# Cross attention: the probability-times-value product moved from a three-pass split to one fp32 matmul, with its buffers, semaphores and piece hand-off reworked

A Trainium2 kernel in raw Bass, reviewed for correctness before it was run.

## The reference

~~~python
import numpy as np
import jax
import jax.numpy as jnp
def _softmax(x, axis=-1):
    return jax.nn.softmax(x, axis=axis)
def _gelu(x):
    return jax.nn.gelu(x, approximate=True)
def _silu(x):
    return jax.nn.silu(x)
def _sigmoid(x):
    return jax.nn.sigmoid(x)
def _layernorm(x, axis=-1, eps=1e-05):
    m = jnp.mean(x, axis=axis, keepdims=True)
    v = jnp.var(x, axis=axis, keepdims=True)
    return (x - m) / jnp.sqrt(v + eps)
def _scatter_add(tgt, idx, src, axis=0):
    return tgt.at[idx].add(src)
def _segment_sum(src, seg, n):
    return jax.ops.segment_sum(src, seg, n)
kernel_name = 'mk_perceiver_d1_seqx_r4_db39cf'
def setup_inputs(seed: int=0):
    np.random.seed(seed)
    _w = jnp.asarray
    def _rec_inputs():
        import jax
        import jax.numpy as jnp
        _rk = jax.random.key(seed)
        x = -0.0005207 + 1.001 * jax.random.normal(jax.random.fold_in(_rk, 1), (1, 256, 1024), jnp.float32)
        _lenS = 256 - jax.random.randint(jax.random.fold_in(_rk, 7), (1,), 0, max(1, 256 // 4) + 1, jnp.int32)
        _lenS2 = 4096 - jax.random.randint(jax.random.fold_in(_rk, 8), (1,), 0, max(1, 4096 // 4) + 1, jnp.int32)
        _ctx_4096P = jax.random.normal(jax.random.fold_in(_rk, 11), (1, 16, 1024), jnp.float32)
        _ctx_4096c = jax.random.dirichlet(jax.random.fold_in(_rk, 511), 0.3 * jnp.ones((16,), jnp.float32), (1, 4096))
        _ctx_4096t = jnp.einsum('bsk,bkd->bsd', _ctx_4096c, _ctx_4096P)
        _ctx_4096t = _ctx_4096t * jax.lax.rsqrt(jnp.mean(jnp.square(_ctx_4096t)) + 1e-12) * 0.953939
        ctx_4096 = -0.00010331 + 0.999899 * (_ctx_4096t + 0.3 * jax.random.normal(jax.random.fold_in(_rk, 611), (1, 4096, 1024), jnp.float32))
        return (x, ctx_4096)
    x, ctx_4096 = _rec_inputs()
    def _L0_xattn_setup():
        import jax, jax.numpy as jnp
        import numpy as np
        import math
        HIDDEN = 1024
        N_HEADS = 32
        HEAD_DIM = 128
        N_KV_HEADS = 4
        N_GROUPS = N_HEADS // N_KV_HEADS
        key = jax.random.key(seed)
        ks = jax.random.split(key, 6)
        B, NL, S = (8, 64, 1024)
        latents = jax.random.normal(ks[0], (B, NL, HIDDEN), dtype=jnp.float32)
        context = jax.random.normal(ks[1], (B, S, HIDDEN), dtype=jnp.float32)
        scale = 1.0 / math.sqrt(HIDDEN)
        Wq = jax.random.normal(ks[2], (HIDDEN, N_HEADS * HEAD_DIM), dtype=jnp.float32) * scale
        Wk = jax.random.normal(ks[3], (HIDDEN, N_KV_HEADS * HEAD_DIM), dtype=jnp.float32) * scale
        Wv = jax.random.normal(ks[4], (HIDDEN, N_KV_HEADS * HEAD_DIM), dtype=jnp.float32) * scale
        Wo = jax.random.normal(ks[5], (N_HEADS * HEAD_DIM, HIDDEN), dtype=jnp.float32) * scale
        return {'latents': latents, 'context': context, 'Wq': Wq, 'Wk': Wk, 'Wv': Wv, 'Wo': Wo}
    _L0_xattn_all = _L0_xattn_setup()
    _L0_xattn_in = {k: v for k, v in _L0_xattn_all.items() if k in ('Wq', 'Wk', 'Wv', 'Wo')}
    del _L0_xattn_all
    def _L0_attn_setup():
        import jax, jax.numpy as jnp
        import numpy as np
        BATCH, SEQ, HIDDEN = (2, 1024, 1024)
        HEADS, HEAD_DIM, BLOCK = (32, 128, 64)
        LAYER_IDX, N_LAYERS = (1, 32)
        EPS = 1e-05
        def _decays():
            base = 1.0 / 2.0 ** (8.0 / HEADS)
            exponent = jnp.arange(HEADS, dtype=jnp.float32) + 1.0
            factor = 1.0 - LAYER_IDX / (N_LAYERS - 1 + 1e-05) + 1e-05
            slope = (base ** exponent * factor)[:, None, None]
            r = jnp.arange(BLOCK, dtype=jnp.float32) + 1.0
            q_decay = jnp.exp(-slope * r[:, None])
            k_decay = jnp.exp(-slope * (BLOCK - r)[:, None])
            diff = r[:, None] - r[None, :]
            diag = slope[None] * diff[None, None]
            diag = jnp.where(diag >= 0, -diag, -jnp.inf)
            diag_decay = jnp.exp(diag)
            block_decay = jnp.exp(-slope * BLOCK)
            return (q_decay, k_decay, diag_decay, block_decay)
        key = jax.random.key(seed)
        ks = jax.random.split(key, 5)
        s = 0.02
        return {'hidden_states': jax.random.normal(ks[0], (BATCH, SEQ, HIDDEN), jnp.float32), 'qkv_w': jax.random.normal(ks[1], (3 * HEADS * HEAD_DIM, HIDDEN), jnp.float32) * s, 'out_w': jax.random.normal(ks[2], (HIDDEN, HEADS * HEAD_DIM), jnp.float32) * s, 'gate_w': jax.random.normal(ks[3], (HEADS * HEAD_DIM, HIDDEN), jnp.float32) * s, 'norm_w': jnp.ones((HEADS * HEAD_DIM,), jnp.float32)}
    _L0_attn_all = _L0_attn_setup()
    _L0_attn_in = {k: v for k, v in _L0_attn_all.items() if k in ('qkv_w', 'out_w', 'gate_w', 'norm_w')}
    del _L0_attn_all
    def _L0_ffn_setup():
        import jax, jax.numpy as jnp
        import numpy as np
        LORA_R = 16
        SCALE = 16.0 / np.sqrt(16.0)
        NUM_EXPERTS = 4
        TOP_K = 2
        IN_F = 1024
        OUT_F = 1024
        key = jax.random.key(seed)
        k_x, k_a, k_b, k_r = jax.random.split(key, 4)
        x = jax.random.normal(k_x, (2, 512, IN_F), dtype=jnp.float32)
        A = jax.random.normal(k_a, (NUM_EXPERTS, LORA_R, IN_F), dtype=jnp.float32) * (1.0 / np.sqrt(IN_F))
        B = jax.random.normal(k_b, (NUM_EXPERTS, OUT_F, LORA_R), dtype=jnp.float32) * 0.02
        Wr = jax.random.normal(k_r, (NUM_EXPERTS, IN_F), dtype=jnp.float32) * 0.02
        return {'x': x, 'A': A, 'B': B, 'Wr': Wr}
    _L0_ffn_all = _L0_ffn_setup()
    _L0_ffn_in = {k: v for k, v in _L0_ffn_all.items() if k in ('A', 'B', 'Wr')}
    del _L0_ffn_all
    return {'x': x, 'ctx_4096': ctx_4096, 'L0_xattn_Wq': _L0_xattn_in['Wq'], 'L0_xattn_Wk': _L0_xattn_in['Wk'], 'L0_xattn_Wv': _L0_xattn_in['Wv'], 'L0_xattn_Wo': _L0_xattn_in['Wo'], 'L0_attn_qkv_w': _L0_attn_in['qkv_w'], 'L0_attn_out_w': _L0_attn_in['out_w'], 'L0_attn_gate_w': _L0_attn_in['gate_w'], 'L0_attn_norm_w': _L0_attn_in['norm_w'], 'L0_ffn_A': _L0_ffn_in['A'], 'L0_ffn_B': _L0_ffn_in['B'], 'L0_ffn_Wr': _L0_ffn_in['Wr']}
def reference(x, ctx_4096, L0_xattn_Wq, L0_xattn_Wk, L0_xattn_Wv, L0_xattn_Wo, L0_attn_qkv_w, L0_attn_out_w, L0_attn_gate_w, L0_attn_norm_w, L0_ffn_A, L0_ffn_B, L0_ffn_Wr):
    import jax
    import jax.numpy as jnp
    def _L0_xattn_ref(latents, context, Wq, Wk, Wv, Wo):
        import jax, jax.numpy as jnp
        import numpy as np
        import math
        HIDDEN = 1024
        N_HEADS = 32
        HEAD_DIM = 128
        N_KV_HEADS = 4
        N_GROUPS = N_HEADS // N_KV_HEADS
        b, q_len, _ = latents.shape
        kv_len = q_len + context.shape[1]
        hidden_states = jnp.concatenate([context, latents], axis=1)
        q = (latents @ Wq).reshape(b, q_len, N_KV_HEADS, N_GROUPS, HEAD_DIM)
        k = (hidden_states @ Wk).reshape(b, kv_len, N_KV_HEADS, HEAD_DIM)
        v = (hidden_states @ Wv).reshape(b, kv_len, N_KV_HEADS, HEAD_DIM)
        scale = 1.0 / math.sqrt(HEAD_DIM)
        scores = jnp.einsum('bqhgd,bkhd->bhgqk', q, k) * scale
        attn = jax.nn.softmax(scores.astype(jnp.float32), axis=-1).astype(q.dtype)
        out = jnp.einsum('bhgqk,bkhd->bqhgd', attn, v)
        out = out.reshape(b, q_len, N_HEADS * HEAD_DIM)
        return out @ Wo
    def _L0_attn_ref(hidden_states, qkv_w, out_w, gate_w, norm_w):
        import jax, jax.numpy as jnp
        import numpy as np
        BATCH, SEQ, HIDDEN = (2, 1024, 1024)
        HEADS, HEAD_DIM, BLOCK = (32, 128, 64)
        LAYER_IDX, N_LAYERS = (1, 32)
        EPS = 1e-05
        def _decays():
            base = 1.0 / 2.0 ** (8.0 / HEADS)
            exponent = jnp.arange(HEADS, dtype=jnp.float32) + 1.0
            factor = 1.0 - LAYER_IDX / (N_LAYERS - 1 + 1e-05) + 1e-05
            slope = (base ** exponent * factor)[:, None, None]
            r = jnp.arange(BLOCK, dtype=jnp.float32) + 1.0
            q_decay = jnp.exp(-slope * r[:, None])
            k_decay = jnp.exp(-slope * (BLOCK - r)[:, None])
            diff = r[:, None] - r[None, :]
            diag = slope[None] * diff[None, None]
            diag = jnp.where(diag >= 0, -diag, -jnp.inf)
            diag_decay = jnp.exp(diag)
            block_decay = jnp.exp(-slope * BLOCK)
            return (q_decay, k_decay, diag_decay, block_decay)
        b, s, _ = hidden_states.shape
        h, d, bs = (HEADS, HEAD_DIM, BLOCK)
        nb = s // bs
        q_decay, k_decay, diag_decay, block_decay = _decays()
        qkv = jax.nn.silu(hidden_states @ qkv_w.T)
        qkv = qkv.reshape(b, s, h, 3, d)
        q = jnp.moveaxis(qkv[:, :, :, 0], 2, 1)
        k = jnp.moveaxis(qkv[:, :, :, 1], 2, 1)
        v = jnp.moveaxis(qkv[:, :, :, 2], 2, 1)
        def to_blocks(x):
            return jnp.moveaxis(x.reshape(b, h, nb, bs, d), 2, 0)
        qb, kb, vb = (to_blocks(q), to_blocks(k), to_blocks(v))
        def step(kv, blk):
            cq, ck, cv = blk
            scores = jnp.einsum('bhnd,bhmd->bhnm', cq, ck) * diag_decay
            intra = jnp.einsum('bhnm,bhmd->bhnd', scores, cv)
            inter = jnp.einsum('bhnd,bhde->bhne', cq * q_decay, kv)
            kv_next = kv * block_decay + jnp.einsum('bhnd,bhne->bhde', ck * k_decay, cv)
            return (kv_next, intra + inter)
        kv0 = jnp.zeros((b, h, d, d), hidden_states.dtype)
        _, out_blocks = jax.lax.scan(step, kv0, (qb, kb, vb))
        attn = jnp.moveaxis(out_blocks, 0, 2)
        attn = attn.reshape(b, h, s, d).transpose(0, 2, 1, 3).reshape(b, s, h * d)
        xf = attn.astype(jnp.float32)
        xf = xf * jax.lax.rsqrt(jnp.mean(xf * xf, axis=-1, keepdims=True) + EPS)
        normed = norm_w * xf.astype(attn.dtype)
        gate = jax.nn.sigmoid(hidden_states @ gate_w.T)
        return gate * normed @ out_w.T
    def _L0_ffn_ref(x, A, B, Wr):
        import jax, jax.numpy as jnp
        import numpy as np
        LORA_R = 16
        SCALE = 16.0 / np.sqrt(16.0)
        NUM_EXPERTS = 4
        TOP_K = 2
        IN_F = 1024
        OUT_F = 1024
        orig_shape = x.shape
        flat = x.reshape(-1, orig_shape[-1])
        logits = flat @ Wr.T
        topk_vals, topk_idx = jax.lax.top_k(logits, TOP_K)
        T = flat.shape[0]
        neg_inf = jnp.finfo(logits.dtype).min
        sparse = jnp.full_like(logits, neg_inf)
        rows = jnp.arange(T)[:, None]
        sparse = sparse.at[rows, topk_idx].set(topk_vals)
        gates = jax.nn.softmax(sparse, axis=-1)
        mid = jnp.einsum('tf,erf->ter', flat, A)
        all_deltas = jnp.einsum('ter,eor->teo', mid, B) * SCALE
        delta = jnp.sum(gates[:, :, None] * all_deltas, axis=1)
        return delta.reshape(*orig_shape[:-1], -1)
    x = x + _L0_xattn_ref(_layernorm(x, axis=-1), ctx_4096, L0_xattn_Wq, L0_xattn_Wk, L0_xattn_Wv, L0_xattn_Wo)
    x = x + _L0_attn_ref(_layernorm(x, axis=-1), L0_attn_qkv_w, L0_attn_out_w, L0_attn_gate_w, L0_attn_norm_w)
    x = x + _L0_ffn_ref(_layernorm(x, axis=-1), L0_ffn_A, L0_ffn_B, L0_ffn_Wr)
    return x
_drawn_inputs = setup_inputs
def setup_inputs(seed=0):
    import zlib
    import numpy as np
    out = dict(_drawn_inputs(seed))
    spreads = {'L0_attn_norm_w': (1.0, 0.2)}
    factors = {}
    for name, (base, spread) in spreads.items():
        noise = np.random.default_rng([zlib.crc32(name.encode()), seed]).standard_normal(out[name].shape)
        drawn = base * np.exp(spread * noise) if base else spread * noise
        out[name] = jnp.asarray(drawn.astype(out[name].dtype))
    for name, factor in factors.items():
        out[name] = (out[name] * factor).astype(out[name].dtype)
    return out
~~~

## The kernel before

This version passed the check below.

Parts that the change does not touch are left out, as marked.

~~~python
from contextlib import ExitStack
import numpy as np
import concourse.bass as bass
from concourse import mybir
F32 = mybir.dt.float32
F32R = mybir.dt.float32r
ALU = mybir.AluOpType
ACT = mybir.ActivationFunctionType
AX = mybir.AxisListType
P = 128
HIDDEN = 1024
KT = HIDDEN // P
TOK = 256
QT = TOK // P
CTX = 4096
KV = CTX + TOK
KVT = KV // P
HEADS = 32
D = 128
KVH = 4
GROUP = HEADS // KVH
SCALE = 1.0 / float(np.sqrt(D))
EPS = 1e-5
BANK = 512
CCHUNK = 512
NCHUNK = CTX // CCHUNK
EXPERTS = 4
PIECES = 4
PIECE = KV // PIECES
FIRST = 3
LORA = 16
ER = EXPERTS * LORA
class Alloc:
    def __init__(self, nc, ctx, prefix):
        self.nc, self.ctx, self.prefix = nc, ctx, prefix
    def sb(self, name, shape, dt=F32):
        return self.ctx.enter_context(self.nc.sbuf_tensor(self.prefix + name, shape, dt))
    def ps(self, name, shape, dt=F32):
        return self.ctx.enter_context(self.nc.psum_tensor(self.prefix + name, shape, dt))
    def sem(self, name):
        return self.ctx.enter_context(self.nc.semaphore(self.prefix + name))
# ... lines 42 to 47 left out
class Shared:
    def __init__(self, a):
# ... lines 50 to 57 left out
        self.first_weight = [carve(region, FIRST * PIECE, KT, D) for region in self.r]
def three_pass(pe, out, w_hi, w_lo, m_hi, m_lo, first, last):
    pe.matmul(out, w_hi, m_hi, start=first, stop=False)
    pe.matmul(out, w_hi, m_lo, start=False, stop=False)
# ... lines 62 to 65 left out
class LayerNorm:
# ... lines 67 to 90 left out
    def dve_rows(self, dve, t):
# ... lines 92 to 103 left out
        dve.tensor_scalar(self.h[:, t, :], self.x_sb[:, t, :], self.mv[:, t, 0:1], self.rstd[:, one],
                          ALU.subtract, ALU.mult).then_inc(self.h_ready, 1)
    def act_root(self, act, t):
        act.wait_ge(self.small[t], 4)
# ... lines 108 to 114 left out
    def act_hi(self, act):
        for b in range(KT // 2):
            act.wait_ge(self.turned_ready, b + 1)
            act.activation(self.hT_hi[:, 2 * b:2 * b + 2, :], self.turned[:, 2 * b:2 * b + 2, :],
                           ACT.Copy).then_inc(self.hi_ready, 1)
    def dve_lo(self, dve):
        for b in range(KT // 2):
            dve.wait_ge(self.hi_ready, b + 1)
            dve.tensor_tensor(self.hT_lo[:, 2 * b:2 * b + 2, :], self.turned[:, 2 * b:2 * b + 2, :],
                              f32(self.hT_hi[:, 2 * b:2 * b + 2, :]), ALU.subtract).then_inc(self.lo_ready, 1)
def project_keys_values(nc, x, ctxT, wk, wv, wq, x_sb, hT_hi, hT_lo, ident, kT_dram, v_dram, shared):
    with ExitStack() as ctx:
# ... lines 127 to 160 left out
        VT = CCHUNK // P
# ... lines 162 to 173 left out
        def _(sp):
# ... lines 175 to 193 left out
            sp.wait_ge(k_stored, 16 * NCHUNK)
            sp.dma_start(first_raw[1], kT_dram[0, :, 0:FIRST * PIECE]).then_inc(first_in, 16)
            store(sp, NCHUNK - 1, VT, k_out)
            store(sp, NCHUNK, QT, shared.last_keys)
        def copy_keys(act, c, n, k_out=k_out):
            for g in range(KVH):
                act.wait_ge(k_ready, KVH * c + g + 1)
                act.activation(k_out[:, g, 0:n], k_ps[:, g, 0:n], ACT.Copy).then_inc(k_copied, 1)
        def next_hi(act, c, par):
            act.wait_ge(c_in, 16 * (c + 1))
            act.wait_ge(v_ready, VT * c)
            act.activation(c_hi[par][:, :, :], c_raw[:, :, :], ACT.Copy).then_inc(c_hi_ready, 1)
        @block.scalar
        def _(act):
            act.sem_inc(k_copied, KVH)
            for k in range(KT):
                act.wait_ge(tile_in[k], 32)
                act.activation(wk_hi[:, k, :], w_raw[:, k, :], ACT.Copy).then_inc(w_hi_ready, 1)
                act.activation(c_hi[0][:, k, :], c_raw[:, k, :], ACT.Copy).then_inc(c0_hi_ready, 1)
            for k in range(KT):
                act.wait_ge(tile_in[k], 48)
                act.activation(wv_hi[:, k, :], w_raw[:, k, :], ACT.Copy).then_inc(w_hi_ready, 1)
            act.wait_ge(c_in, 16)
            act.activation(c_hi[1][:, :, :], c_raw[:, :, :], ACT.Copy).then_inc(c_hi_ready, 1)
            copy_keys(act, 0, CCHUNK)
            for t in range(QT):
# ... lines 220 to 230 left out
            for i in range(2):
                act.wait_ge(first_in, 16 * (i + 1))
                act.activation(first_split[0][i], first_raw[i], ACT.Copy).then_inc(first_hi_ready, 1)
            act.wait_ge(first_lo_ready, 2)
            copy_keys(act, NCHUNK, TOK, shared.last_keys)
        @block.gpsimd
        def _(pool):
            for i in range(2):
                pool.wait_ge(first_hi_ready, i + 1)
                pool.tensor_tensor(first_split[1][i], first_raw[i], f32(first_split[0][i]),
                                   ALU.subtract).then_inc(first_lo_ready, 1)
        def copy_values(dve, c, tiles):
            dve.wait_ge(v_stored, 16 * (c + 1))
# ... lines 244 to 246 left out
        def split_low(dve, c, par):
            dve.wait_ge(c_hi_ready, c)
            dve.tensor_tensor(c_lo[par][:, :, :], c_raw[:, :, :], f32(c_hi[par][:, :, :]),
                              ALU.subtract).then_inc(c_lo_ready, 1)
        @block.vector
        def _(dve):
            dve.sem_inc(v_copied, VT)
            for k in range(KT):
                dve.wait_ge(w_hi_ready, k + 1)
                dve.tensor_tensor(wk_lo[:, k, :], w_raw[:, k, :], f32(wk_hi[:, k, :]), ALU.subtract).then_inc(w_lo_ready, 1)
                dve.wait_ge(c0_hi_ready, k + 1)
                dve.tensor_tensor(c_lo[0][:, k, :], c_raw[:, k, :], f32(c_hi[0][:, k, :]), ALU.subtract).then_inc(c0_lo_ready, 1)
            for k in range(KT):
                dve.wait_ge(w_hi_ready, KT + k + 1)
                dve.tensor_tensor(wv_lo[:, k, :], w_raw[:, k, :], f32(wv_hi[:, k, :]), ALU.subtract).then_inc(w_lo_ready, 1)
            split_low(dve, 1, 1)
            dve.wait_ge(x_in, 16)
# ... lines 264 to 277 left out
            copy_values(dve, NCHUNK, QT)
        def keys(pe, c, hi, lo, n):
            for g in range(KVH):
                pe.wait_ge(k_copied, KVH * c + g + 1)
# ... lines 282 to 285 left out
                last.then_inc(k_ready, 1)
        def values(pe, c, hi, lo, tiles, t0=0):
            for t in range(t0, tiles):
                pe.wait_ge(v_copied, VT * c + t + 1)
# ... lines 290 to 322 left out
            values(pe, NCHUNK, hT_hi, hT_lo, QT)
PAIRS = KVT // 2
UNITS = [(qt, c0, min(BANK, KV - c0)) for qt in range(QT) for c0 in range(0, KV, BANK)]
NU = len(UNITS)
UPR = NU // QT
NS = 4
NPT = 3
LAG = 2
S_LAST = 11
DOUBLE = NU - 1 - S_LAST
UNITS_OF_STEP = [range(2 * j, 2 * j + 2) if j < DOUBLE else range(j + DOUBLE, j + DOUBLE + 1) if j <= S_LAST
                 else range(0) for j in range(PAIRS)]
Q_STEPS = range(S_LAST + 1, PAIRS - 1)
def piece_of(end):
    return (end - 1) // PIECE
def cross_attention(nc, wq, kT_dram, v_dram, hT_hi, hT_lo, ident, oT_dram, shared, proj):
    with ExitStack() as ctx:
        a = Alloc(nc, ctx, "xa_")
        v_hi = a.sb("v_hi", [P, KV], F32R)
        v_lo = a.sb("v_lo", [P, KV], F32R)
        kT_hi, kT_lo = shared.r
        rows = [[shared.f if (i, t) == (0, 0) else a.sb(f"rows{i}{t}", [P, KV]) for t in range(QT)] for i in range(2)]
        stage = [shared.stage[:, i * PIECE:(i + 1) * PIECE] for i in range(2)]
        w_raw = a.sb("w_raw", [P, KT, D])
        w_hi = a.sb("w_hi", [P, KT, D], F32R)
        w_lo = a.sb("w_lo", [P, KT, D], F32R)
        qT_hi = a.sb("qT_hi", [P, TOK], F32R)
        qT_lo = a.sb("qT_lo", [P, TOK], F32R)
        pT_hi = [a.sb(f"pT_hi{i}", [P, 2, TOK], F32R) for i in range(NPT)]
        pT_lo = [a.sb(f"pT_lo{i}", [P, 2, TOK], F32R) for i in range(NPT)]
        maxima = a.sb("maxima", [P, 2, QT, UPR])
        neg_max = a.sb("neg_max", [P, 2, QT])
        sums = a.sb("sums", [P, 2, QT, PIECES])
        total = a.sb("total", [P, QT])
        inverse = a.sb("inverse", [P, QT])
        ones = a.sb("ones", [P, P], F32R)
        diag_hi = a.sb("diag_hi", [P, TOK], F32R)
        diag_lo = a.sb("diag_lo", [P, TOK], F32R)
        scale_rows = a.sb("scale_rows", [P, TOK])
        o_out = [shared.out[:, i, :] for i in range(2)]
        s_ps = a.ps("s_ps", [P, NS, BANK])
        t_ps = a.ps("t_ps", [P, 2, 2, TOK])
        o_ps = a.ps("o_ps", [P, 2, TOK])
        m_ps = a.ps("m_ps", [P, 2, TOK])
        piece_asked = a.sem("piece_asked")
        piece_in = [a.sem(f"piece_in{i}") for i in range(2)]
        piece_hi = a.sem("piece_hi")
        piece_lo = a.sem("piece_lo")
        w_in = a.sem("w_in")
        w_hi_ready = a.sem("w_hi_ready")
        w_lo_ready = a.sem("w_lo_ready")
        q_ready = a.sem("q_ready")
        q_hi_ready = a.sem("q_hi_ready")
        q_lo_ready = a.sem("q_lo_ready")
        s_ready = a.sem("s_ready")
        s_drained = a.sem("s_drained")
        max_ready = a.sem("max_ready")
        exp_done = a.sem("exp_done")
        turned = a.sem("turned")
        pT_hi_ready = a.sem("pT_hi_ready")
        pT_lo_ready = a.sem("pT_lo_ready")
        pv_done = a.sem("pv_done")
        sum_ready = a.sem("sum_ready")
        ones_set = a.sem("ones_set")
        diag_ready = a.sem("diag_ready")
        spread = a.sem("spread")
        spread_copied = a.sem("spread_copied")
        o_ready = a.sem("o_ready")
        o_stored = proj.stored
        block = ctx.enter_context(nc.Block())
        def slots(eng, kv_head_slot):
            def kv_head(g, last):
                for u in range(2):
                    kv_head_slot(eng, g, GROUP * g + u, u, last)
                with eng.Fori(1, GROUP // 2 - 1) as i:
                    for par in range(2):
                        kv_head_slot(eng, g, GROUP * g + 2 * i + par, 2 + par, last)
                for u in range(GROUP - 2, GROUP):
                    kv_head_slot(eng, g, GROUP * g + u, u, last)
# ... lines 402 to 404 left out
        def flags(u, last):
            return not (last and u == GROUP - 1), not (last and u >= GROUP - 2)
        def ahead(n, par, j):
            return (n, par, j + LAG) if j + LAG < PAIRS else (n + 1, 1 - par, j + LAG - PAIRS)
        def pt_free(n, j):
            last = j - NPT if j >= NPT else max(x for x in range(PAIRS) if x % NPT == j) - PAIRS
            return NPT + PAIRS * n + last + 1
        def load_weight(sp, n):
            sp.wait_ge(w_lo_ready, n + 1)
            sp.dma_start(w_raw[:, :, :], wq[bass.ds(n, 1)].rearrange("h p k d -> p (h k) d")).then_inc(w_in, 16)
        def load_piece(sp, g, i):
            sp.wait_ge(piece_lo, 2 * PIECES * g + i + 1)
            sp.sem_inc(piece_asked, 1)
            source = (kT_dram[bass.ds(g, 1)].rearrange("g p n -> (g p) n") if i < PIECES else
                      v_dram[bass.ds(g, 1)].rearrange("g p t d -> (g p) (t d)"))
            c0 = i % PIECES * PIECE
            sp.dma_start(stage[i % 2][:, :], source[:, c0:c0 + PIECE]).then_inc(piece_in[i % 2], 16)
        def store_o(sp, n, par):
            sp.wait_ge(o_ready, n + 2)
            sp.dma_start(oT_dram[bass.ds(n, 1)].rearrange("h p n -> (h p) n"), o_out[par]).then_inc(o_stored[par], 16)
        def sync_slot(sp, g, n, u, last):
# ... lines 426 to 430 left out
            if not last and u == GROUP - 1:
                for i in range(PIECES, 2 * PIECES):
                    load_piece(sp, g + 1, i)
            if last and u == GROUP - 1:
                sp.wait_ge(s_ready, NU * HEADS)
                sp.wait_ge(turned, PAIRS * (HEADS - 1))
                sp.wait_ge(piece_lo, 2 + 2 * PIECES * KVH)
                for par in range(2):
                    sp.wait_ge(o_stored[par], 16 * (HEADS // 2))
# ... lines 440 to 443 left out
        def _(sp):
            for par in range(2):
                sp.sem_inc(o_stored[par], 16)
            sp.sem_inc(w_in, 16)
            for i in range(FIRST):
                sp.sem_inc(piece_in[i % 2], 16)
            sp.wait_ge(shared.k_stored, 16 * (NCHUNK + 2))
            sp.wait_ge(shared.v_stored, 16 * (NCHUNK + 2))
            for i in range(FIRST, PIECES):
                load_piece(sp, 0, i)
            load_weight(sp, 1)
            load_piece(sp, 0, 4)
            load_piece(sp, 0, 5)
            load_piece(sp, 0, 6)
            load_piece(sp, 0, 7)
            slots(sp, sync_slot)
        def act_piece(act, g, i, first=False):
            act.wait_ge(piece_in[i % 2], 16 * (PIECES * g + i // 2 + 1))
            end = (i % PIECES + 1) * PIECE
            if not first and i < PIECES:
                act.wait_ge(s_ready, NU * (GROUP * g - 1) + UPR + -(-end // BANK))
            if not first and PIECES <= i < 2 * PIECES - 2:
                act.wait_ge(pv_done, NPT + PAIRS * (GROUP * g - 1) + -(-end // (2 * P)))
            if i >= 2 * PIECES - 2:
                act.wait_ge(pv_done, NPT + PAIRS * GROUP * g)
            to = (kT_hi if i < PIECES else v_hi)[:, end - PIECE:end]
            act.activation(to, stage[i % 2][:, :], ACT.Copy).then_inc(piece_hi, 1)
        def act_weight(act, n):
            act.wait_ge(w_in, 16 * (n + 1))
            act.wait_ge(q_ready, n + 1)
            act.activation(w_hi[:, :, :], w_raw[:, :, :], ACT.Copy).then_inc(w_hi_ready, 1)
        def act_query(act, n):
            act.wait_ge(q_ready, n + 2)
            act.activation(qT_hi[:, :], m_ps[:, 0, :], ACT.Copy).then_inc(q_hi_ready, 1)
        def act_exp(act, n, par, qt, e):
            row = rows[par][qt][:, e * PIECE:(e + 1) * PIECE]
            act.wait_ge(max_ready, QT * n + qt + 1)
            act.activation(row, row, ACT.Exp, bias=neg_max[:, par, qt:qt + 1],
                           accum_out=sums[:, par, qt, e:e + 1]).then_inc(exp_done, 1)
        def act_turned(act, n, par, j):
            act.wait_ge(turned, PAIRS * n + j + 1)
            act.wait_ge(pv_done, pt_free(n, j))
            act.activation(pT_hi[j % NPT][:, :, :], t_ps[:, (par * PAIRS + j) % 2, :, :],
                           ACT.Copy).then_inc(pT_hi_ready, 1)
        def act_slot(act, g, n, u, last):
            par = u % 2
            has_next, has_after = flags(u, last)
            for j in range(PAIRS):
                if has_next or j + LAG < PAIRS:
                    act_turned(act, *ahead(n, par, j))
                if u == 0 and j in (0, 2):
                    act_piece(act, g, 2 * PIECES - 2 + j // 2)
                if j in (1, 3):
                    act_exp(act, n, par, 1, 2 + j // 2)
                if has_after and j == 5:
                    act_weight(act, n + 2)
                if has_next and 6 <= j <= 9:
                    act_exp(act, n + 1, 1 - par, 0, j - 6)
                if j == 10:
                    act.wait_ge(spread, n + 1)
                    act.activation(scale_rows[:, :], m_ps[:, 1, :], ACT.Copy).then_inc(spread_copied, 1)
                if not last and u == GROUP - 2 and j in (8, 10, 12, 14):
                    act_piece(act, g + 1, (j - 8) // 2)
                if not last and u == GROUP - 1 and j in (6, 10):
                    act_piece(act, g + 1, PIECES + (j - 6) // 4)
                if has_next and 12 <= j <= 13:
                    act_exp(act, n + 1, 1 - par, 1, j - 12)
                if has_after and j == Q_STEPS[-1]:
                    act_query(act, n + 2)
                if not has_next and j == 6:
                    proj.high(act, 0, 0)
        @block.scalar
        def _(act):
            act.sem_inc(spread_copied, 1)
            act.sem_inc(w_hi_ready, 1)
            act.sem_inc(piece_hi, FIRST)
            act_query(act, 0)
            for i in range(FIRST, PIECES):
                act_piece(act, 0, i, first=True)
            act_weight(act, 1)
            act_piece(act, 0, PIECES, first=True)
            for e in range(PIECES):
                act_exp(act, 0, 0, 0, e)
            act_piece(act, 0, PIECES + 1, first=True)
            act_exp(act, 0, 0, 1, 0)
            act_query(act, 1)
            act_exp(act, 0, 0, 1, 1)
            for j in range(LAG):
                act_turned(act, 0, 0, j)
            slots(act, act_slot)
        def pool_piece(pool, g, i):
            pool.wait_ge(piece_hi, 2 * PIECES * g + i + 1)
            at = slice(i % PIECES * PIECE, (i % PIECES + 1) * PIECE)
            hi, lo = (kT_hi, kT_lo) if i < PIECES else (v_hi, v_lo)
            pool.tensor_tensor(lo[:, at], stage[i % 2][:, :], f32(hi[:, at]), ALU.subtract).then_inc(piece_lo, 1)
        def pool_weight(pool, n):
            pool.wait_ge(w_hi_ready, n + 1)
            pool.tensor_tensor(w_lo[:, :, :], w_raw[:, :, :], f32(w_hi[:, :, :]), ALU.subtract).then_inc(w_lo_ready, 1)
        def pool_slot(pool, g, n, u, last):
            if u == 0:
                for i in range(2 * PIECES - 2, 2 * PIECES):
                    pool_piece(pool, g, i)
            if flags(u, last)[1]:
                pool_weight(pool, n + 2)
            if not last and u == GROUP - 2:
                for i in range(PIECES):
                    pool_piece(pool, g + 1, i)
            if not last and u == GROUP - 1:
                for i in range(PIECES, 2 * PIECES - 2):
                    pool_piece(pool, g + 1, i)
            if last and u == GROUP - 1:
                proj.low(pool, 0, 0)
        @block.gpsimd
        def _(pool):
            pool.memset(f32(ones[:, :]), 1.0).then_inc(ones_set, 1)
            pool.sem_inc(w_lo_ready, 1 + 1)
            pool.sem_inc(piece_lo, 2 + FIRST)
            for i in range(FIRST, PIECES):
                pool_piece(pool, 0, i)
# ... lines 563 to 566 left out
        def dve_query(dve, n):
            dve.wait_ge(q_hi_ready, n + 1)
            dve.tensor_tensor(qT_lo[:, :], m_ps[:, 0, :], f32(qT_hi[:, :]), ALU.subtract).then_inc(q_lo_ready, 1)
        def dve_scores(dve, n, par, k):
            qt, c0, width = UNITS[k]
# ... lines 572 to 574 left out
            if k % UPR == UPR - 1:
                dve.wait_ge(s_drained, NS + NU * n + k + 1)
                dve.tensor_reduce(neg_max[:, par, qt:qt + 1], maxima[:, par, qt, :], AX.X, ALU.max,
                                  negate=True).then_inc(max_ready, 1)
        def dve_inverse(dve, n, par):
            dve.wait_ge(exp_done, QT * PIECES * (n + 1))
            dve.tensor_reduce(total[:, :], sums[:, par, :, :], AX.X, ALU.add).then_inc(sum_ready, 1)
            dve.wait_ge(sum_ready, 2 * n + 1)
            dve.reciprocal(inverse[:, :], total[:, :]).then_inc(sum_ready, 1)
            dve.wait_ge(sum_ready, 2 * n + 2)
            for qt in range(QT):
                dve.tensor_scalar(diag_hi[:, qt * P:(qt + 1) * P], ident[:, :], inverse[:, qt:qt + 1], None,
                                  ALU.mult).then_inc(diag_ready, 1)
            for qt in range(QT):
                at = slice(qt * P, (qt + 1) * P)
                dve.wait_ge(diag_ready, 2 * QT * n + qt + 1)
                dve.scalar_tensor_tensor(out=diag_lo[:, at], in0=ident[:, :], scalar=inverse[:, qt:qt + 1],
                                         in1=f32(diag_hi[:, at]), op0=ALU.mult, op1=ALU.subtract).then_inc(diag_ready, 1)
        def dve_turned(dve, n, par, j):
            dve.wait_ge(pT_hi_ready, PAIRS * n + j + 1)
            dve.tensor_tensor(pT_lo[j % NPT][:, :, :], t_ps[:, (par * PAIRS + j) % 2, :, :],
                              f32(pT_hi[j % NPT][:, :, :]), ALU.subtract).then_inc(pT_lo_ready, 1)
        def dve_output(dve, n, par):
            dve.wait_ge(spread_copied, n + 2)
            dve.wait_ge(o_stored[par], 8 * (n - par) + 16)
            dve.wait_ge(pv_done, NPT + PAIRS * (n + 1))
            dve.tensor_tensor(o_out[par], o_ps[:, par, :], scale_rows[:, :], ALU.mult).then_inc(o_ready, 1)
        def dve_slot(dve, g, n, u, last):
            par = u % 2
            has_next, has_after = flags(u, last)
            for j in range(PAIRS):
                if j == PAIRS - 1:
                    dve_output(dve, n, par)
                if has_next or j + LAG < PAIRS:
                    dve_turned(dve, *ahead(n, par, j))
                if has_next:
                    for k in UNITS_OF_STEP[j]:
                        dve_scores(dve, n + 1, 1 - par, k)
                if j == 6:
                    dve_inverse(dve, n, par)
                if has_after and j == Q_STEPS[-1]:
                    dve_query(dve, n + 2)
        @block.vector
        def _(dve):
            dve.sem_inc(s_drained, NS)
            dve.sem_inc(pT_lo_ready, 2)
            dve.sem_inc(o_ready, 1)
            dve_query(dve, 0)
            dve.wait_ge(shared.k_stored, 16 * (NCHUNK + 2))
            for k in range(NU):
                dve_scores(dve, 0, 0, k)
            dve_query(dve, 1)
            for j in range(LAG):
                dve_turned(dve, 0, 0, j)
            slots(dve, dve_slot)
        def pe_query(pe, n, k0, k1, weight=(w_hi, w_lo)):
            hi, lo = weight
            if k0 == 0:
                pe.wait_ge(w_lo_ready, n + 2)
            for k in range(k0, k1):
                last = three_pass(pe, m_ps[:, 0, :], hi[:, k, :], lo[:, k, :], hT_hi[:, k, :], hT_lo[:, k, :],
                                  k == 0, k == KT - 1)
            if k1 == KT:
                last.then_inc(q_ready, 1)
        def pe_scores(pe, g, n, par, k):
            qt, c0, width = UNITS[k]
            if k == 0:
                pe.wait_ge(q_lo_ready, n + 1)
            if g is not None and qt == 0:
                pe.wait_ge(piece_lo, 2 + 2 * PIECES * g + piece_of(c0 + width) + 1)
            pe.wait_ge(s_drained, NU * n + k + 1)
            q, key = slice(qt * P, (qt + 1) * P), slice(c0, c0 + width)
            three_pass(pe, s_ps[:, (par * NU + k) % NS, 0:width], qT_hi[:, q], qT_lo[:, q],
                       kT_hi[:, key], kT_lo[:, key], True, True).then_inc(s_ready, 1)
        def pe_turn(pe, n, par, j):
            done = piece_of(2 * P * (j + 1)) + 1
            pe.wait_ge(exp_done, QT * PIECES * n + PIECES * (QT - 1) + done)
            pe.wait_ge(pT_lo_ready, PAIRS * n + j + 1)
            for t in range(2):
                at = slice((2 * j + t) * P, (2 * j + t + 1) * P)
                for qt in range(QT):
                    last = pe.transpose(t_ps[:, (par * PAIRS + j) % 2, t, qt * P:(qt + 1) * P],
                                        rows[par][qt][:, at], ident[:, :])
            last.then_inc(turned, 1)
        def pe_values(pe, g, n, par, j):
            if g is not None and (j == 0 or piece_of(2 * P * (j + 1)) > piece_of(2 * P * j)):
                pe.wait_ge(piece_lo, 2 + 2 * PIECES * g + PIECES + piece_of(2 * P * (j + 1)) + 1)
            if j == 0:
                pe.wait_ge(o_ready, n + 1)
            pe.wait_ge(pT_lo_ready, 2 + PAIRS * n + j + 1)
            for t in range(2):
                at = slice((2 * j + t) * P, (2 * j + t + 1) * P)
                last = three_pass(pe, o_ps[:, par, :], v_hi[:, at], v_lo[:, at], pT_hi[j % NPT][:, t, :],
                                  pT_lo[j % NPT][:, t, :], j == 0 and t == 0, j == PAIRS - 1 and t == 1)
            last.then_inc(pv_done, 1)
        def pe_slot(pe, g, n, u, last):
            par = u % 2
            has_next, has_after = flags(u, last)
            for j in range(PAIRS):
                if j >= PAIRS - LAG:
                    pe_values(pe, g if u == 0 else None, n, par, j)
                if has_next or j + LAG < PAIRS:
                    pe_turn(pe, *ahead(n, par, j))
                if has_next:
                    for k in UNITS_OF_STEP[j]:
                        pe_scores(pe, g + 1 if u == GROUP - 1 else None, n + 1, 1 - par, k)
                if j == 8:
                    pe.wait_ge(diag_ready, 2 * QT * (n + 1))
                    pe.matmul(m_ps[:, 1, :], ones[:, :], diag_hi[:, :], start=True, stop=False)
                    pe.matmul(m_ps[:, 1, :], ones[:, :], diag_lo[:, :], start=False, stop=True).then_inc(spread, 1)
                if has_after and j in Q_STEPS:
                    if j == Q_STEPS[0]:
                        pe.wait_ge(spread_copied, n + 2)
                    k = 2 * (j - Q_STEPS[0])
                    pe_query(pe, n + 2, k, k + 2)
                if j < PAIRS - LAG:
                    pe_values(pe, g if u == 0 else None, n, par, j)
        @block.tensor
        def _(pe):
            pe.sem_inc(q_ready, 1)
            pe.sem_inc(pv_done, NPT)
            pe.wait_ge(ones_set, 1)
            pe_query(pe, 0, 0, KT, shared.first_weight)
            for k in range(NU):
                pe_scores(pe, 0, 0, 0, k)
            pe_query(pe, 1, 0, KT)
            for j in range(LAG):
                pe_turn(pe, 0, 0, j)
            slots(pe, pe_slot)
HP = 2
STEPS = HEADS // HP
SPLITS = 1 + HP
class Projection:
# ... lines 708 to 722 left out
    def high(self, act, s, par):
        act.wait_ge(self.step_in[par], 16 * (s - par) + 32)
        act.activation(self.s_hi[par], self.s_raw[par], ACT.Copy).then_inc(self.hi_ready, 1)
        for h in range(HP):
            act.activation(self.w_hi[par][:, h, :], self.w_raw[par][:, h, :], ACT.Copy).then_inc(self.hi_ready, 1)
    def low(self, eng, s, par):
        eng.wait_ge(self.hi_ready, SPLITS * s + 1)
        eng.tensor_tensor(self.s_lo[par], self.s_raw[par], f32(self.s_hi[par]), ALU.subtract).then_inc(self.lo_ready, 1)
        for h in range(HP):
            eng.wait_ge(self.hi_ready, SPLITS * s + 2 + h)
            eng.tensor_tensor(self.w_lo[par][:, h, :], self.w_raw[par][:, h, :], f32(self.w_hi[par][:, h, :]),
                              ALU.subtract).then_inc(self.lo_ready, 1)
def project_out(nc, name, proj, x_sb, h, hT_hi, hT_lo, ident, stores, prefetch, prefetches,
                norm=None, meanwhile=None):
# ... lines 737 to 861 left out
HPAIRS = HEADS // 2
class PairWeights:
# ... lines 864 to 873 left out
    def load_half(self, sp, part, half):
        at = slice(half * KT // 2, (half + 1) * KT // 2)
        sp.dma_start(self.raw[part][:, at, :], self.w[part][0, :, at, :]).then_inc(self.arrived[part], 16)
    def first_pair(self, pool):
        for part in range(2):
            pool.wait_ge(self.arrived[part], 32)
            pool.tensor_copy(self.hi[part][:, :, :], self.raw[part][:, :, :]).then_inc(self.hi_ready[part], 1)
            pool.wait_ge(self.hi_ready[part], 1)
            pool.tensor_tensor(self.lo[part][:, :, :], self.raw[part][:, :, :], f32(self.hi[part][:, :, :]),
                               ALU.subtract).then_inc(self.lo_ready[part], 1)
def linear_attention(nc, weights, decay, norm_w, hT_hi, hT_lo, zT_dram, square_sum, proj, shared):
    with ExitStack() as ctx:
# ... lines 886 to 978 left out
        def act_split(act, part, p):
            act.wait_ge(w_in[part], 16 * (p + 2))
            act.activation(w_hi[part][:, :, :], raw[part][:, :, :], ACT.Copy).then_inc(w_hi_ready[part], 1)
        def act_qk(act, p):
            for h in range(2):
                act.wait_ge(qk_ready, 2 * p + h + 1)
                act.activation(sig_qk[:, h, :, :], qk_ps[:, h, :, :], ACT.Sigmoid).then_inc(qk_sig, 1)
            for h in range(2):
                act.wait_ge(qk_done, 2 * p + h + 1)
                act.activation(qk_hi[:, h, :, :], qk[:, h, :, :], ACT.Copy).then_inc(qk_hi_ready, 1)
        def act_v(act, p):
            act.wait_ge(v_ready, p + 1)
            act.activation(sig_v[:, :, :], v_ps[:, :, :], ACT.Sigmoid).then_inc(v_sig, 1)
            act.wait_ge(v_done, p + 1)
            act.activation(v_hi[:, :, :], v[:, :, :], ACT.Copy).then_inc(v_hi_ready, 1)
        def act_gate(act, p):
            act.wait_ge(z_ready, 2 * p + 2)
            act.wait_ge(g_ready, p + 1)
            act.activation(gate[:, :, :], g_ps[:, :, :], ACT.Sigmoid).then_inc(gate_ready, 1)
        def act_decayed(act, p):
            for h in range(2):
                act.wait_ge(m_ready, 4 * p + 2 * h + 2)
                for jt, at in parts:
                    act.activation(m_hi[:, h, jt, at], m[:, h, jt, at], ACT.Copy).then_inc(m_hi_ready, 1)
        def act_squares(act, p):
            act.wait_ge(o_ready, p + 1)
            act.wait_ge(sq_added, p + 1)
            act.activation(squares[:, :, :], o_ps[:, :, :], ACT.Square).then_inc(sq_ready, 1)
        def act_pair(act, p, prefetch):
            act_decayed(act, p - 1)
# ... lines 1009 to 1032 left out
        def dve_split(dve, part, p):
            dve.wait_ge(w_hi_ready[part], p + 1)
            dve.tensor_tensor(w_lo[part][:, :, :], raw[part][:, :, :], f32(w_hi[part][:, :, :]),
                              ALU.subtract).then_inc(w_lo_ready[part], 1)
        def dve_qk(dve, p):
            for h in range(2):
                dve.wait_ge(qk_sig, 2 * p + h + 1)
                dve.tensor_tensor(qk[:, h, :, :], qk_ps[:, h, :, :], sig_qk[:, h, :, :], ALU.mult).then_inc(qk_done, 1)
            for h in range(2):
                dve.wait_ge(qk_hi_ready, 2 * p + h + 1)
                dve.tensor_tensor(qk_lo[:, h, :, :], qk[:, h, :, :], f32(qk_hi[:, h, :, :]), ALU.subtract).then_inc(qk_lo_ready, 1)
        def dve_v(dve, p):
            dve.wait_ge(v_sig, p + 1)
            dve.tensor_tensor(v[:, :, :], v_ps[:, :, :], sig_v[:, :, :], ALU.mult).then_inc(v_done, 1)
            dve.wait_ge(v_hi_ready, p + 1)
            dve.tensor_tensor(v_lo[:, :, :], v[:, :, :], f32(v_hi[:, :, :]), ALU.subtract).then_inc(v_lo_ready, 1)
        def dve_decayed(dve, p):
            dve.wait_ge(dec_in, 16 * (p + 1))
            for h in range(2):
                dve.wait_ge(a_ready, 2 * p + h + 1)
                for jt, at in parts:
                    dve.tensor_tensor(m[:, h, jt, at], a_ps[:, h, jt, at], dec[:, h, 0:TOK - jt * P], ALU.mult).then_inc(m_ready, 1)
            for h in range(2):
                dve.wait_ge(m_hi_ready, 4 * p + 2 * h + 2)
                for jt, at in parts:
                    dve.tensor_tensor(m_lo[:, h, jt, at], m[:, h, jt, at], f32(m_hi[:, h, jt, at]), ALU.subtract).then_inc(m_lo_ready, 1)
        def dve_z(dve, p):
            dve.wait_ge(sq_ready, p + 2)
            dve.wait_ge(gate_ready, p + 1)
            dve.wait_ge(z_stored, 16 * (p + 1))
            for h in range(2):
                dve.scalar_tensor_tensor(out=z[:, h, :], in0=gate[:, h, :], scalar=norm[:, bass.ds(2 * p + h, 1)],
                                         in1=o_ps[:, h, :], op0=ALU.mult, op1=ALU.mult).then_inc(z_ready, 1)
        def dve_pair(dve, p, prefetch):
            dve_decayed(dve, p - 1)
# ... lines 1068 to 1155 left out
def lora_mixture(nc, wra_hi, wra_lo, wb_hi, wb_lo, hT_hi, hT_lo, ident, ones, x_sb, out):
    LORA_SCALE = 16.0 / float(np.sqrt(16.0))
    with ExitStack() as ctx:
# ... lines 1159 to 1220 left out
        def _(act):
            act.wait_ge(ah_ready, 1)
            act.activation(ahlT[:, :], ahlT_ps[:, 0:TOK], ACT.Copy).then_inc(ah_copied, 1)
            act.wait_ge(small, 1)
            for t in range(QT):
                act.activation(e[:, t, :], lm[:, t, 0:EXPERTS], ACT.Exp, bias=neg_max[:, t:t + 1]).then_inc(exp_ready, 1)
        @block.vector
        def _(dve):
# ... lines 1229 to 1265 left out
            dve.wait_ge(gmT_ready, 2)
            dve.tensor_tensor(gmT_lo[:, :], gmT[:, :], f32(gmT_hi[:, :]), ALU.subtract).then_inc(gmT_ready, 1)
            for t in range(QT):
                for b in range(2):
# ... lines 1270 to 1272 left out
def perceiver_layer(nc, x, ctxT, wk, wv, wq, wo, w_qk, w_gv, decay, norm_w, w_out, w_ra, w_b, out):
    kT_dram = nc.dram_tensor("kT_scratch", (KVH, D, KV), F32, kind="Internal").ap()
    v_dram = nc.dram_tensor("v_scratch", (KVH, P, KVT, D), F32, kind="Internal").ap()
    oT_dram = nc.dram_tensor("oT_scratch", (HEADS, D, TOK), F32, kind="Internal").ap()
    zT_dram = nc.dram_tensor("zT_scratch", (HEADS, D, TOK), F32, kind="Internal").ap()
# ... lines 1278 to 1349 left out
def kernel(x, ctx_4096, L0_xattn_Wq, L0_xattn_Wk, L0_xattn_Wv, L0_xattn_Wo, L0_attn_qkv_w, L0_attn_out_w,
# ... lines 1351 to 1375 left out
    for name, value in data.items():
        value = np.ascontiguousarray(value)
        arrays[f"in_{name}"] = value
        args.append(nc.dram_tensor(f"in_{name}", value.shape, mybir.dt.from_np(value.dtype), kind="ExternalInput").ap())
    out = nc.dram_tensor("out", (QT, P, HIDDEN), F32, kind="ExternalOutput").ap()
# ... lines 1381 to 1384 left out
~~~

## The change

The product of attention probabilities and values no longer splits both operands into high and low float32r parts. It keeps one fp32 `v` and one fp32 `pT` per slot and issues a single fp32 matmul per key tile. ScalarE alone now evacuates the transposed probabilities, so VectorE loses `dve_turned`, and `pT_ready` replaces the two old semaphores. GpSimd subtracts only for key pieces. For value pieces it passes ScalarE's completion on to `piece_lo`, so every existing wait keeps its count.

~~~diff
--- before.py
+++ after.py
@@ -337,20 +337,18 @@
     return (end - 1) // PIECE
 def cross_attention(nc, wq, kT_dram, v_dram, hT_hi, hT_lo, ident, oT_dram, shared, proj):
     with ExitStack() as ctx:
         a = Alloc(nc, ctx, "xa_")
-        v_hi = a.sb("v_hi", [P, KV], F32R)
-        v_lo = a.sb("v_lo", [P, KV], F32R)
+        v = a.sb("v", [P, KV])
         kT_hi, kT_lo = shared.r
         rows = [[shared.f if (i, t) == (0, 0) else a.sb(f"rows{i}{t}", [P, KV]) for t in range(QT)] for i in range(2)]
         stage = [shared.stage[:, i * PIECE:(i + 1) * PIECE] for i in range(2)]
         w_raw = a.sb("w_raw", [P, KT, D])
         w_hi = a.sb("w_hi", [P, KT, D], F32R)
         w_lo = a.sb("w_lo", [P, KT, D], F32R)
         qT_hi = a.sb("qT_hi", [P, TOK], F32R)
         qT_lo = a.sb("qT_lo", [P, TOK], F32R)
-        pT_hi = [a.sb(f"pT_hi{i}", [P, 2, TOK], F32R) for i in range(NPT)]
-        pT_lo = [a.sb(f"pT_lo{i}", [P, 2, TOK], F32R) for i in range(NPT)]
+        pT = [a.sb(f"pT{i}", [P, 2, TOK]) for i in range(NPT)]
         maxima = a.sb("maxima", [P, 2, QT, UPR])
         neg_max = a.sb("neg_max", [P, 2, QT])
         sums = a.sb("sums", [P, 2, QT, PIECES])
         total = a.sb("total", [P, QT])
@@ -378,10 +376,9 @@
         s_drained = a.sem("s_drained")
         max_ready = a.sem("max_ready")
         exp_done = a.sem("exp_done")
         turned = a.sem("turned")
-        pT_hi_ready = a.sem("pT_hi_ready")
-        pT_lo_ready = a.sem("pT_lo_ready")
+        pT_ready = a.sem("pT_ready")
         pv_done = a.sem("pv_done")
         sum_ready = a.sem("sum_ready")
         ones_set = a.sem("ones_set")
         diag_ready = a.sem("diag_ready")
@@ -465,9 +462,9 @@
             if not first and PIECES <= i < 2 * PIECES - 2:
                 act.wait_ge(pv_done, NPT + PAIRS * (GROUP * g - 1) + -(-end // (2 * P)))
             if i >= 2 * PIECES - 2:
                 act.wait_ge(pv_done, NPT + PAIRS * GROUP * g)
-            to = (kT_hi if i < PIECES else v_hi)[:, end - PIECE:end]
+            to = (kT_hi if i < PIECES else v)[:, end - PIECE:end]
             act.activation(to, stage[i % 2][:, :], ACT.Copy).then_inc(piece_hi, 1)
         def act_weight(act, n):
             act.wait_ge(w_in, 16 * (n + 1))
             act.wait_ge(q_ready, n + 1)
@@ -482,10 +479,10 @@
                            accum_out=sums[:, par, qt, e:e + 1]).then_inc(exp_done, 1)
         def act_turned(act, n, par, j):
             act.wait_ge(turned, PAIRS * n + j + 1)
             act.wait_ge(pv_done, pt_free(n, j))
-            act.activation(pT_hi[j % NPT][:, :, :], t_ps[:, (par * PAIRS + j) % 2, :, :],
-                           ACT.Copy).then_inc(pT_hi_ready, 1)
+            act.activation(pT[j % NPT][:, :, :], t_ps[:, (par * PAIRS + j) % 2, :, :],
+                           ACT.Copy).then_inc(pT_ready, 1)
         def act_slot(act, g, n, u, last):
             par = u % 2
             has_next, has_after = flags(u, last)
             for j in range(PAIRS):
@@ -516,8 +513,9 @@
         def _(act):
             act.sem_inc(spread_copied, 1)
             act.sem_inc(w_hi_ready, 1)
             act.sem_inc(piece_hi, FIRST)
+            act.sem_inc(pT_ready, 2)
             act_query(act, 0)
             for i in range(FIRST, PIECES):
                 act_piece(act, 0, i, first=True)
             act_weight(act, 1)
@@ -532,11 +530,13 @@
                 act_turned(act, 0, 0, j)
             slots(act, act_slot)
         def pool_piece(pool, g, i):
             pool.wait_ge(piece_hi, 2 * PIECES * g + i + 1)
+            if i >= PIECES:
+                pool.sem_inc(piece_lo, 1)
+                return
             at = slice(i % PIECES * PIECE, (i % PIECES + 1) * PIECE)
-            hi, lo = (kT_hi, kT_lo) if i < PIECES else (v_hi, v_lo)
-            pool.tensor_tensor(lo[:, at], stage[i % 2][:, :], f32(hi[:, at]), ALU.subtract).then_inc(piece_lo, 1)
+            pool.tensor_tensor(kT_lo[:, at], stage[i % 2][:, :], f32(kT_hi[:, at]), ALU.subtract).then_inc(piece_lo, 1)
         def pool_weight(pool, n):
             pool.wait_ge(w_hi_ready, n + 1)
             pool.tensor_tensor(w_lo[:, :, :], w_raw[:, :, :], f32(w_hi[:, :, :]), ALU.subtract).then_inc(w_lo_ready, 1)
         def pool_slot(pool, g, n, u, last):
@@ -589,12 +589,8 @@
                 at = slice(qt * P, (qt + 1) * P)
                 dve.wait_ge(diag_ready, 2 * QT * n + qt + 1)
                 dve.scalar_tensor_tensor(out=diag_lo[:, at], in0=ident[:, :], scalar=inverse[:, qt:qt + 1],
                                          in1=f32(diag_hi[:, at]), op0=ALU.mult, op1=ALU.subtract).then_inc(diag_ready, 1)
-        def dve_turned(dve, n, par, j):
-            dve.wait_ge(pT_hi_ready, PAIRS * n + j + 1)
-            dve.tensor_tensor(pT_lo[j % NPT][:, :, :], t_ps[:, (par * PAIRS + j) % 2, :, :],
-                              f32(pT_hi[j % NPT][:, :, :]), ALU.subtract).then_inc(pT_lo_ready, 1)
         def dve_output(dve, n, par):
             dve.wait_ge(spread_copied, n + 2)
             dve.wait_ge(o_stored[par], 8 * (n - par) + 16)
             dve.wait_ge(pv_done, NPT + PAIRS * (n + 1))
@@ -604,10 +600,8 @@
             has_next, has_after = flags(u, last)
             for j in range(PAIRS):
                 if j == PAIRS - 1:
                     dve_output(dve, n, par)
-                if has_next or j + LAG < PAIRS:
-                    dve_turned(dve, *ahead(n, par, j))
                 if has_next:
                     for k in UNITS_OF_STEP[j]:
                         dve_scores(dve, n + 1, 1 - par, k)
                 if j == 6:
@@ -616,17 +610,14 @@
                     dve_query(dve, n + 2)
         @block.vector
         def _(dve):
             dve.sem_inc(s_drained, NS)
-            dve.sem_inc(pT_lo_ready, 2)
             dve.sem_inc(o_ready, 1)
             dve_query(dve, 0)
             dve.wait_ge(shared.k_stored, 16 * (NCHUNK + 2))
             for k in range(NU):
                 dve_scores(dve, 0, 0, k)
             dve_query(dve, 1)
-            for j in range(LAG):
-                dve_turned(dve, 0, 0, j)
             slots(dve, dve_slot)
         def pe_query(pe, n, k0, k1, weight=(w_hi, w_lo)):
             hi, lo = weight
             if k0 == 0:
@@ -648,9 +639,9 @@
                        kT_hi[:, key], kT_lo[:, key], True, True).then_inc(s_ready, 1)
         def pe_turn(pe, n, par, j):
             done = piece_of(2 * P * (j + 1)) + 1
             pe.wait_ge(exp_done, QT * PIECES * n + PIECES * (QT - 1) + done)
-            pe.wait_ge(pT_lo_ready, PAIRS * n + j + 1)
+            pe.wait_ge(pT_ready, PAIRS * n + j + 1)
             for t in range(2):
                 at = slice((2 * j + t) * P, (2 * j + t + 1) * P)
                 for qt in range(QT):
                     last = pe.transpose(t_ps[:, (par * PAIRS + j) % 2, t, qt * P:(qt + 1) * P],
@@ -660,13 +651,13 @@
             if g is not None and (j == 0 or piece_of(2 * P * (j + 1)) > piece_of(2 * P * j)):
                 pe.wait_ge(piece_lo, 2 + 2 * PIECES * g + PIECES + piece_of(2 * P * (j + 1)) + 1)
             if j == 0:
                 pe.wait_ge(o_ready, n + 1)
-            pe.wait_ge(pT_lo_ready, 2 + PAIRS * n + j + 1)
+            pe.wait_ge(pT_ready, 2 + PAIRS * n + j + 1)
             for t in range(2):
                 at = slice((2 * j + t) * P, (2 * j + t + 1) * P)
-                last = three_pass(pe, o_ps[:, par, :], v_hi[:, at], v_lo[:, at], pT_hi[j % NPT][:, t, :],
-                                  pT_lo[j % NPT][:, t, :], j == 0 and t == 0, j == PAIRS - 1 and t == 1)
+                last = pe.matmul(o_ps[:, par, :], v[:, at], pT[j % NPT][:, t, :], start=j == 0 and t == 0,
+                                 stop=j == PAIRS - 1 and t == 1)
             last.then_inc(pv_done, 1)
         def pe_slot(pe, g, n, u, last):
             par = u % 2
             has_next, has_after = flags(u, last)
~~~

## The check

The check is the build for the chip, then a run in the instruction-level simulator with its race detector on. The run must end, and the outputs must be finite and agree with the reference within bounds. The ways it can end:

A. it passes
B. a data race: two accesses to the same memory (SBUF, PSUM or DRAM) that nothing orders, a PSUM bank conflict among them
C. a semaphore race: a wait that different increments can meet, or an increment or clear that is not ordered with a wait and can change what the wait sees
D. deadlock or hang: instructions wait on each other for ever, whether the build finds the cycle, the simulator stops, or the run times out
E. NaN or inf turns up in an output or on the way
F. wrong values: finite, but they differ from the reference by more than the check allows
G. a read of memory that was never written or still holds another tile's data, or an access out of bounds
H. the build refuses the kernel: no space, an operand or instruction that the hardware rules do not allow, or a check of the builder such as low-precision accumulation
I. the chip stops the program with an error

## The review, before the run

**`piece_lo`, the hand-off of key and value pieces (highest risk).** It now has two kinds of increment from one engine. Key pieces use `pool.tensor_tensor(kT_lo...).then_inc(piece_lo, 1)`, which fires when the subtraction completes. Value pieces use a bare `pool.sem_inc(piece_lo, 1)`. The Trainium skill's PSUM page says a sequencer instruction waits only for earlier engine instructions to be dispatched, so its increment can fire while they still run. The only wait ahead of the bare increment is on `piece_hi`, which ScalarE raises.

Steady state:
- Piece 4 of group g+1 waits in `act_piece` for `pv_done` of pair 4 of slot 8g+7 (`-(-1088 // 256)` is 5).
- PE issues that product after `pe_scores` of unit 8 in the same step. That unit waits for `piece_lo` at 2+8(g+1)+4, the subtraction of piece 3.
- So piece 3's subtraction precedes piece 4's bare increment. Safe.

Prologue, g = 0:
- `piece_lo` starts at 2+FIRST = 5. The subtraction of piece 3 should bring it to 6, and piece 4 to 7.
- `load_piece(sp, 0, 4)` waits for 5, which is already there.
- `act_piece(act, 0, PIECES, first=True)` skips the `pv_done` wait. `act_weight(act, 1)` waits only on `w_in` and `q_ready`.
- So `piece_hi` can reach 5 with nothing having waited for piece 3's subtraction. That subtraction is 1088 two-input elements on GpSimd, about 2.4 µs at 2.6 cycles each. The two ScalarE copies in between take about 1 µs each.
- The hidden pool lines presumably issue weight 1 and then pieces 4 and 5. The weight wait depends on ScalarE only, so it does not close the gap.
- Value 6 can therefore come from piece 3's subtraction or from piece 4's bare increment.

Two consumers rely on 6 meaning piece 3 is done. `pe_scores` for g = 0 waits `2 + piece_of(...) + 1` = 6 before reading the last quarter of `kT_lo`. `load_piece(sp, 0, 5)` waits for 6 before its DMA overwrites `stage[1]`, which the subtraction still reads. Before the change every `piece_lo` increment after the initial credits sat on an in-order GpSimd instruction, so this ambiguity did not exist.

**`pT_ready` and `t_ps`.** The credit is 2, from `act.sem_inc(pT_ready, 2)` ahead of any counted copy. `pe_turn` for m = 17n+j waits for m+1, so copy m-2 is done and its bank is free. `pe_values` waits for 2+m+1, its own copy. Safe.

**`pT` reuse.** `pt_free` and the `pv_done` credit of 3 are unchanged. Safe.

**`v`.** ScalarE's write reaches PE through `piece_hi`, the pool wait and `piece_lo`. Rewrites wait on `pv_done`. Safe apart from the count above.

**Orders that might have leaned on `dve_turned`:**
- `rows`: exp, transpose, scores, `s_ready`. Kept.
- `sums` and `neg_max`: `max_ready`, `exp_done` and PE order. Kept.
- `diag_hi`/`diag_lo`: `dve_output` waits on `spread_copied` before the next `dve_inverse`. Kept.
- `scale_rows` and the `o_ps` bank: `o_ready` gates the next head's first product. Kept.
- `m_ps` bank: `q_lo_ready`, `diag_ready` and `spread_copied`. Kept.
- `qT_hi`/`qT_lo`: `q_ready` follows the last score matmul in PE order. Kept.

**Totals.** `piece_lo` ends at 5+29 = 34, the final SP wait. No wait exceeds its supply, and DVE now has fewer waits, so no deadlock is seen.

**Build.** Both matmul operands are fp32, output is 256 columns in one bank, and SBUF use shrinks. Tensors move in SBUF, but the visible waits suggest that stores still in flight lie in `shared`.

**Numerics.** A full fp32 product should be no worse than the three-pass split. The start and stop flags cover the 34 key tiles once.

Least trusted: `pool.sem_inc(piece_lo, 1)` in `pool_piece` during the prologue. The forecast turns on whether the detector orders a sequencer increment after the same engine's earlier completion.

A 31%, B 8%, C 54%, D 2%, E 0.5%, F 1.5%, G 1%, H 1.5%, I 0.5%.

Forecast: C.

## The result

The version failed with a semaphore race.

~~~text
SemaphoreRace: Pool (I-3261) increments semaphore 143:xa_piece_lo from 6 to 7 and is not ordered after SP (I-1559)'s wait for it >= 6, which can be met by Pool (I-3257) (incremented it to 6) and also by this update: on hardware the wait may pass after either.
~~~

## The repair

A later version passed the same check. Against the failing version:

~~~diff
--- before.py
+++ after.py
@@ -526,18 +526,19 @@
             act_exp(act, 0, 0, 1, 0)
             act_query(act, 1)
             act_exp(act, 0, 0, 1, 1)
             for j in range(LAG):
                 act_turned(act, 0, 0, j)
             slots(act, act_slot)
         def pool_piece(pool, g, i):
             pool.wait_ge(piece_hi, 2 * PIECES * g + i + 1)
             if i >= PIECES:
+                pool.wait_ge(piece_lo, 2 + 2 * PIECES * g + i)
                 pool.sem_inc(piece_lo, 1)
                 return
             at = slice(i % PIECES * PIECE, (i % PIECES + 1) * PIECE)
             pool.tensor_tensor(kT_lo[:, at], stage[i % 2][:, :], f32(kT_hi[:, at]), ALU.subtract).then_inc(piece_lo, 1)
         def pool_weight(pool, n):
             pool.wait_ge(w_hi_ready, n + 1)
             pool.tensor_tensor(w_lo[:, :, :], w_raw[:, :, :], f32(w_hi[:, :, :]), ALU.subtract).then_inc(w_lo_ready, 1)
         def pool_slot(pool, g, n, u, last):
             if u == 0:
~~~

## Why

**The fault.** `pool_piece` used to raise `piece_lo` only on completing subtractions. After the change, value pieces raise it like this:

`if i >= PIECES:` / `pool.sem_inc(piece_lo, 1)` / `return`

The only wait in front of it in `pool_piece` is `pool.wait_ge(piece_hi, 2 * PIECES * g + i + 1)`, and ScalarE meets that one. In the prologue nothing visible makes the bare increment wait for a subtraction that GpSimd has dispatched but not finished.

**The arithmetic.** `pool.sem_inc(piece_lo, 2 + FIRST)` starts the count at 5. For g = 0 the next two increments are:
- 5 to 6, meant to be the completion of piece 3's `tensor_tensor` into `kT_lo`;
- 6 to 7, the bare increment for piece 4.

These are the two Pool updates in the message, I-3257 to 6 and I-3261 to 7. SP's wait for 6 is in `load_piece(sp, 0, 5)`, since `2 * PIECES * 0 + 5 + 1` is 6. The next two calls, for pieces 6 and 7, wait for 7 and 8; the later visible `load_piece` calls are for g + 1 and wait for 13 or more.

**Why nothing separates them.**
- The wait in `load_piece` for piece 4's DMA is for `piece_lo` >= 5, which the credit meets.
- `act_piece(act, 0, PIECES, first=True)` skips the `pv_done` wait.
- `act_weight(act, 1)` between them waits for `w_in` and `q_ready`.

So `piece_hi` can reach 5 and the bare increment can fire while piece 3's subtraction still runs. The count then reaches 6 without that subtraction. SP's next DMA would write `stage[1]`, which the subtraction reads. PE's wait in `pe_scores` has the same threshold, `2 + 2 * PIECES * g + piece_of(c0 + width) + 1` = 6 for the last quarter of `kT_lo`, so it is exposed in the same way. The tool names only SP's wait.

In the failing run the updates came in the intended order, 6 from I-3257 and 7 from I-3261. The report concerns what may happen, not a wrong value that was seen.

**The repair.** One line does it: `pool.wait_ge(piece_lo, 2 + 2 * PIECES * g + i)`. For g = 0, i = 4 it waits for 6. At that moment only the credit of 5 and piece 3's subtraction can have contributed, so the bare increment can only make 7. Every wait for 6 then means that the subtraction is done.

This is a cure and not a way round the checker. The line adds no edge from SP's wait to the increment. It orders the second increment after the first, and with that alone the check passed. This also fits the earlier version's pass: there the same pair of increments sat on two GpSimd instructions in one queue.

For i = 5, 6 and 7 the preceding increment is itself a bare one from the same sequencer, so the wait adds little. For i = 4 in later groups, PE's wait for piece 3 before the `pv_done` that piece 4 needs already gives the order by reading. A wait only for i = 4 of g = 0 might therefore suffice; not run.

The fp32 `v` and `pT`, `pT_ready` with its credit of 2, and the removal of `dve_turned` are not themselves the fault, though the single fp32 `v` is why value pieces no longer subtract. The repair leaves them alone and the result passed.

**Not settled.** The message does not say what kind of instruction I-3257 is; the credit of 5 and the order of the pieces identify it. What GpSimd does between pieces 3 and 4 stands in lines left out. No run shows corrupted data.

## On a chip

It could do harm on a chip: SP's DMA could overwrite `stage[1]` while GpSimd still reads it, or PE could read the last quarter of `kT_lo` before it is complete. This rests on the code and on the Trainium skill's page "PSUM — Partial Sum Buffer", by which semaphore operations run on the sequencer, which waits for earlier instructions to be dispatched and not to complete. How often it would happen was not measured; by the documented rates the subtraction (about 2.4 µs) and the two ScalarE copies beside it (about 2.1 µs) are close enough that either could finish first, if the weight and piece 4 have landed by then. For the overwrite, the DMA's own start latency (about 0.6 µs to the first byte) would also have to fit before the subtraction ends.

## The review in hindsight

The review was right, and it named the wait the tool reported: `load_piece(sp, 0, 5)` waiting for 6. The deciding step was to split the increments of `piece_lo` by kind, those on a completing `tensor_tensor` against the bare `sem_inc`. It then asked, separately for the prologue and the steady state, what orders a bare increment after the preceding completion.

In the steady state it found the chain through `pv_done` and PE's own wait. In the prologue `first=True` removes that chain, and the arithmetic from the credit of 5 showed that 6 has two possible sources.

It left open whether the detector treats a sequencer increment as ordered after the same engine's earlier completion. The failure, and the repair by a wait on `piece_lo` itself, answer that it does not. No real flaw in the argument shows.

## What to carry to other kernels

When an engine instruction that carried a semaphore increment is replaced by a bare `sem_inc`, check every earlier increment of that semaphore on the same engine. The bare one may arrive before an earlier instruction completes, so a count may no longer say which work is done. Trace the prologue separately, because initial credits and skipped waits can remove the chains that order the steady state. A wait on the same semaphore for the count just before the bare increment restored the order here.
